# A change to a kernel

A Trainium2 kernel in Tile for eight cores. Each change is traced through the code before it is run; then its result is given, and at the end why.

## The inputs

From the reference program:

~~~python
kernel_name = 'mk_xattn_ffn_d1_seqx_r8_b61e9e'
~~~

The reference program's inputs, by name, type and shape, before any split over the cores:

~~~text
x: bfloat16 [64, 128, 128]
ctx_1024: bfloat16 [64, 120, 128]
L0_xattn_wq: bfloat16 [128, 128]
L0_xattn_bq: bfloat16 [128]
L0_xattn_wk: bfloat16 [128, 128]
L0_xattn_bk: bfloat16 [128]
L0_xattn_wv: bfloat16 [128, 128]
L0_xattn_bv: bfloat16 [128]
L0_xattn_wo: bfloat16 [128, 128]
L0_xattn_bo: bfloat16 [128]
L0_ffn_gate_w: bfloat16 [8, 128]
L0_ffn_expert_bias: bfloat16 [8]
L0_ffn_w1: bfloat16 [8, 128, 352]
L0_ffn_w2: bfloat16 [8, 352, 128]
L0_ffn_w3: bfloat16 [8, 128, 352]
~~~

## The kernel

This version passes the check below. Lines that stand in the diff are not repeated here, as marked.

~~~python
import concourse.bass as bass
import concourse.tile as tile
from concourse import mybir
from concourse.masks import make_identity
F32 = mybir.dt.float32
BF16 = mybir.dt.bfloat16
I32 = mybir.dt.int32
U32 = mybir.dt.uint32
ALU = mybir.AluOpType
ACTF = mybir.ActivationFunctionType
AX = mybir.AxisListType
_AXES = ("core_a", "core_b", "hbm")
def input_shard_spec():
    return {"x": (_AXES, None, None), "ctx_1024": (_AXES, None, None)}
def kernel(tc, ins, outs):
    nc = tc.nc
    S, K, D, H, E, HID = 128, 120, 128, 16, 8, 352
    G = 4
    HP = 384
    W = 258
    out = outs[0]
    with (
        tc.sbuf_pool(name="const", bufs=1) as const,
        tc.sbuf_pool(name="work", bufs=4) as work,
        tc.sbuf_pool(name="probs", bufs=4) as probs,
        tc.psum_pool(name="ps_s", bufs=2) as ps_s,
        tc.psum_pool(name="ps", bufs=3) as ps,
        tc.psum_pool(name="ps_o", bufs=1) as ps_o,
        tc.sbuf_pool(name="moe", bufs=8) as moe,
    ):
        xv = ins["x"].rearrange("(g b) s d -> g (b s) d", g=G).rearrange("g (p i) d -> p g i d", i=2)
        cv = ins["ctx_1024"].rearrange("(g b) s d -> g (b s) d", g=G).rearrange("g (p i) d -> p g i d", i=2)
        xt = const.tile([S, G, 2, D], BF16, name="xt")
        ct = const.tile([K, G, 2, D], BF16, name="ct")
        wraw = const.tile([D, 4, D], BF16, name="wraw")
        brows = const.tile([1, 4, D], BF16, name="brows")
        gw = const.tile([E, D], BF16, name="gw")
        ebias = const.tile([128, E], F32, name="ebias")
        eb8 = const.tile([E, E], BF16, name="eb8")
        ebc = const.tile([E, 1], BF16, name="ebc")
        w1 = const.tile([D, E, HP], BF16, name="w1")
        w3 = const.tile([D, E, HP], BF16, name="w3")
        w2 = const.tile([128, E, 3, D], BF16, name="w2")
        nc.sync.dma_start(out=xt[:, 0], in_=xv[:, 0])
        nc.scalar.dma_start(out=ct[:, 0], in_=cv[:, 0])
        nc.sync.dma_start(out=wraw[:, 0, :], in_=ins["L0_xattn_wq"][:, :])
        nc.scalar.dma_start(out=wraw[:, 1, :], in_=ins["L0_xattn_wk"][:, :])
        nc.sync.dma_start(out=brows[:, 0, :], in_=ins["L0_xattn_bq"][:].unsqueeze(0))
        nc.scalar.dma_start(out=brows[:, 1, :], in_=ins["L0_xattn_bk"][:].unsqueeze(0))
        nc.sync.dma_start(out=eb8[:], in_=ins["L0_ffn_expert_bias"][:].partition_broadcast(E))
        nc.sync.dma_start(out=ebc[:], in_=ins["L0_ffn_expert_bias"][:].unsqueeze(1))
        nc.sync.dma_start(out=wraw[:, 2, :], in_=ins["L0_xattn_wv"][:, :])
        nc.sync.dma_start(out=xt[:, 1:4], in_=xv[:, 1:4])
        nc.sync.dma_start(out=ct[:, 1:4], in_=cv[:, 1:4])
        nc.sync.dma_start(out=wraw[:, 3, :], in_=ins["L0_xattn_wo"][:, :])
# ... lines 56 to 107 stand in the diff
                one = bass.ds(e, 1)
                nc.sync.dma_start(out=w1[:, p : p + 1, 0:HID], in_=ins["L0_ffn_w1"][one].rearrange("e d h -> d e h"))
                nc.sync.dma_start(out=w3[:, p : p + 1, 0:HID], in_=ins["L0_ffn_w3"][one].rearrange("e d h -> d e h"))
                w2e = ins["L0_ffn_w2"][one]
                nc.sync.dma_start(
# ... lines 113 to 282 stand in the diff
            top = work.tile([S, C, 8], F32, name="top")
            idx = work.tile([S, C, 8], U32, name="idx")
            for c in range(C):
                nc.vector.max(top[:, c, :], sb[:, c, :])
            for c in range(C):
                nc.vector.max_index(idx[:, c, :], top[:, c, :], sb[:, c, :])
# ... lines 289 to 314 stand in the diff
        def shaped(ap, e, c):
            v = ap[:, 0:W] if e < 4 else ap[:, W - 1 :: -1]
            return v.shape_from_register(shp[(c % 4) * 8 + e])
        T = [dict() for _ in range(8)]
        def onehot(c):
            g, i = c // 2, c % 2
            O = T[c]["O"] = moe.tile([S, 2, 256], BF16, name="O")
            x2s = T[c]["x2s"] = moe.tile([S, 2, D], BF16, name="x2s")
            nc.gpsimd.tensor_tensor(
                x2s[:],
                x2[g][:, i, :].unsqueeze(1).to_broadcast([S, 2, D]),
                sel_s[c // 4][:, c % 4, :].unsqueeze(2).to_broadcast([S, 2, D]),
                ALU.mult,
            )
            for j in range(2):
                nc.vector.tensor_scalar(O[:, j, :], io256[:], pos[c // 4][:, c % 4, j : j + 1], None, ALU.is_equal)
        def gather(c):
            O, x2s = T[c]["O"], T[c]["x2s"]
            xp = ps.tile([D, 256], F32, name="xp", tag="p")
            for j in range(2):
                nc.tensor.matmul(xp[:], x2s[:, j, :], O[:, j, :], start=(j == 0), stop=(j == 1))
            nc.scalar.copy(xs_b[c][:, 1 : W - 1], xp[:])
        def scatter_matrix(c):
            O = T[c]["O"]
            sp = ps.tile([128, 2, S], F32, name="scp", tag="p")
            for k in range(2):
                for j in range(2):
                    nc.tensor.matmul(sp[:, k, :], O[:, j, 128 * k : 128 * k + 128], ident[:], start=(j == 0), stop=(j == 1))
            Sm = T[c]["Sm"] = moe.tile([128, 2, S], BF16, name="Sm")
            nc.vector.tensor_copy(Sm[:], sp[:])
        def widths(c):
            nc.tensor.load(pe_regs, wid[c // 4][0:1, c % 4, :])
            for q in range(2):
                step = 1 if q == 0 else -1
                nc.tensor.move_shape(
                    [shp[(c % 4) * 8 + 4 * q + k] for k in range(4)], [[(step, pe_regs[4 * q + k])] for k in range(4)]
                )
        def up(c, t):
            hp = T[c][t] = ps_s.tile([128, 2, 512], F32, name="hp", tag="sp")
            for k, w in enumerate((w1, w3)):
                for e in ORDER:
                    nc.tensor.matmul(
                        shaped(hp[:, k], e, c), w[:, e, 128 * t : 128 * t + 128], shaped(xs_b[c], e, c),
                        start=True, stop=True, skip_group_check=True,
                    )
        def silu(c, t):
            a = T[c]["a", t] = moe.tile([128, 256], BF16, name="a")
            return nc.scalar.activation(a[:], T[c][t][:, 0, 1 : W - 1], ACTF.Silu)
        def mul(c, t):
            nc.vector.tensor_tensor(hT_b[c][:, t, 1 : W - 1], T[c]["a", t][:], T[c][t][:, 1, 1 : W - 1], ALU.mult)
        def down(c):
            yp = T[c]["yp"] = ps_o.tile([D, 512], F32, name="yp", tag="op")
            for e in ORDER:
                for t in range(3):
                    nc.tensor.matmul(
                        shaped(yp, e, c), w2[:, e, t, :], shaped(hT_b[c][:, t], e, c),
                        start=(t == 0), stop=(t == 2), skip_group_check=True,
                    )
        def y_rows(c):
            yT = T[c]["yT"] = moe.tile([D, 256], BF16, name="yT")
            nc.scalar.copy(yT[:], T[c]["yp"][:, 1 : W - 1])
        def y_transpose(c):
            ytp = ps.tile([128, 2, D], BF16, name="ytp", tag="p")
            for k in range(2):
                nc.tensor.transpose(ytp[:, k, :], T[c]["yT"][:, 128 * k : 128 * k + 128], ident[:])
            y = T[c]["y"] = moe.tile([128, 2, D], BF16, name="y")
            nc.vector.tensor_copy(y[:], ytp[:])
        def combine(c):
            g, i = c // 2, c % 2
            rp = ps.tile([S, D], F32, name="rp", tag="p")
# ... lines 385 to 467 stand in the diff
~~~

## The check

Each version is built for the chip and then run in the instruction-level simulator with its race detector on. The run must end, and the outputs must be finite and agree with the reference within bounds. A version can fail by a data race, a semaphore race, a deadlock, NaN or inf, wrong values, a read of memory that it has not written, or a refusal by the build. The simulator fills memory that was never written with NaN and refuses most reads of bytes that still belong to an earlier tile. Tile gives a tile its slot at its first write; tiles of one tag take their slots in the order in which the code first writes them, while other ready work may be reordered; a deadlock over slots is found when the kernel is built.

## Change 1, to the kernel above

~~~diff
--- before.py
+++ after.py
@@ -56,52 +56,101 @@
         nc.sync.dma_start(out=brows[:, 2, :], in_=ins["L0_xattn_bv"][:].unsqueeze(0))
         nc.sync.dma_start(out=brows[:, 3, :], in_=ins["L0_xattn_bo"][:].unsqueeze(0))
         nc.sync.dma_start(out=gw[:], in_=ins["L0_ffn_gate_w"][:, :])
-        nc.scalar.preload_act_table(ACTF.Exp)
         nhalf = const.tile([128, 8], F32, name="nhalf")
-        nc.vector.memset(nhalf[:], -0.5)
         ones1 = const.tile([1, 128], BF16, name="ones1")
-        nc.vector.memset(ones1[:], 1.0)
         ones = const.tile([128, 128], BF16, name="ones")
-        nc.vector.memset(ones[:], 1.0)
         ident = const.tile([128, 128], BF16, name="ident")
-        make_identity(nc, ident[:])
         mask4 = const.tile([128, 4], F32, name="mask4")
-        nc.vector.tensor_reduce(
-            mask4[:], ident[:].rearrange("p (g j d) -> p j g d", g=4, j=4), axis=AX.XY, op=ALU.add
-        )
         va = [const.tile([K, 2, H, 9], BF16, name=f"va{g}") for g in range(G)]
-        for g in range(G):
-            nc.vector.memset(va[g][:, :, :, 8:9], 1.0)
         permT = const.tile([E, E], BF16, name="permT")
         order_i = const.tile([1, E], I32, name="order_i")
         ebb = const.tile([E, 128], BF16, name="ebb")
-        def expert_order():
-            lt = const.tile([E, E], F32, name="lt")
+        lt = const.tile([E, E], F32, name="lt")
+        ecol = const.tile([E, 1], F32, name="ecol")
+        ecb = const.tile([E, 1], BF16, name="ecb")
+        place = const.tile([E, E], F32, name="place")
+        own = const.tile([E, 1], F32, name="own")
+        gt = const.tile([E, E], F32, name="gt")
+        eq = const.tile([E, E], F32, name="eq")
+        rank = const.tile([E, 1], F32, name="rank")
+        wT = [const.tile([D, D], BF16, name=f"wT{i}") for i in range(4)]
+        bias_f = const.tile([D, 2], F32, name="bias_f")
+        gT = const.tile([D, E], BF16, name="gT")
+        xtb = const.tile([S, 2 * G, D], F32, name="xtb")
+        bb = const.tile([S, D], F32, name="bb")
+        brow = const.tile([1, D], BF16, name="brow")
+        bvb = const.tile([D, 1], BF16, name="bvb")
+        xh = [const.tile([S, 2, D], BF16, name=f"xh{g}") for g in range(G)]
+        qm = [const.tile([D, 4, 2, S], BF16, name=f"qm{g}") for g in range(G)]
+        kT = [const.tile([D, 2, K], BF16, name=f"kT{g}") for g in range(G)]
+        x1 = [const.tile([S, 2, D], F32, name=f"x1_{g}") for g in range(G)]
+        x2 = [const.tile([S, 2, D], BF16, name=f"x2_{g}") for g in range(G)]
+        x2T = [const.tile([D, 2, S], BF16, name=f"x2T_{g}") for g in range(G)]
+        tri = const.tile([128, 128], BF16, name="tri")
+        io8 = const.tile([128, E], F32, name="io8")
+        io256 = const.tile([128, 256], BF16, name="io256")
+        xs_b = [const.tile([D, W], BF16, name=f"xs{c}") for c in range(8)]
+        hT_b = [const.tile([128, 3, W], BF16, name=f"hT{c}") for c in range(8)]
+        pos = [const.tile([S, 4, 2], F32, name=f"pos{h}") for h in range(2)]
+        sel_s = [const.tile([S, 4, 2], F32, name=f"sel{h}") for h in range(2)]
+        wid = [const.tile([1, 4, 8], I32, name=f"wid{h}") for h in range(2)]
+        res = [const.tile([S, 2, D], BF16, name=f"res{g}") for g in range(G)]
+        every = [const.tile([S, 8, 2 * D], BF16, name=f"every{g}") for g in range(G)]
+        ov = out.rearrange("(r g b) s d -> r g (b s) d", r=8, g=G).rearrange("r g (p i) d -> p g r (i d)", i=2)
+        sc = 1.0 / (8.0 ** 0.5)
+        steps = []
+        def at(t, fn, *args):
+            steps.append((t, len(steps), fn, args))
+        def dve(t, name, *args, **kw):
+            at(t, lambda: getattr(nc.vector, name)(*args, **kw))
+        def pool(t, name, *args, **kw):
+            at(t, lambda: getattr(nc.gpsimd, name)(*args, **kw))
+        nc.scalar.preload_act_table(ACTF.Exp)
+        dve(8.6, "memset", nhalf[:], -0.5)
+        dve(8.6, "memset", ones1[:], 1.0)
+        dve(8.6, "memset", ones[:], 1.0)
+        for g in range(G):
+            dve(8.7, "memset", va[g][:, :, :, 8:9], 1.0)
+        at(8.6, lambda: make_identity(nc, ident[:]))
+        dve(11.6, "tensor_reduce", mask4[:], ident[:].rearrange("p (g j d) -> p j g d", g=4, j=4), axis=AX.XY, op=ALU.add)
+        def late_constants():
+            kw = dict(channel_multiplier=0, allow_small_or_imprecise_dtypes=True)
             nc.gpsimd.memset(lt[:], 1.0)
             nc.gpsimd.affine_select(
                 out=lt[:], in_=lt[:], compare_op=ALU.is_gt, fill=0.0, base=0, pattern=[[-1, E]], channel_multiplier=1
             )
-            ecol = const.tile([E, 1], F32, name="ecol")
             nc.gpsimd.iota(ecol[:], pattern=[[0, 1]], base=0, channel_multiplier=1, allow_small_or_imprecise_dtypes=True)
-            ecb = const.tile([E, 1], BF16, name="ecb")
+            nc.gpsimd.iota(place[:, 0:4], pattern=[[-2, 4]], base=6, **kw)
+            nc.gpsimd.iota(place[:, 4:8], pattern=[[2, 4]], base=1, **kw)
+        def later_constants():
+            kw = dict(channel_multiplier=0, allow_small_or_imprecise_dtypes=True)
+            nc.gpsimd.memset(tri[:], 1.0)
+            nc.gpsimd.affine_select(
+                out=tri[:], in_=tri[:], compare_op=ALU.is_gt, fill=0.0, base=0, pattern=[[1, 128]], channel_multiplier=-1
+            )
+            nc.gpsimd.iota(io8[:], pattern=[[1, E]], base=0, **kw)
+            nc.gpsimd.iota(io256[:], pattern=[[1, 256]], base=0, **kw)
+            nc.gpsimd.memset(w1[:, :, HID:HP], 0.0)
+            nc.gpsimd.memset(w3[:, :, HID:HP], 0.0)
+            nc.gpsimd.memset(w2[96:128, :, 2, :], 0.0)
+            for c in range(8):
+                nc.gpsimd.memset(xs_b[c][:, 0 : W : W - 1], 0.0)
+                nc.gpsimd.memset(hT_b[c][:, :, 0 : W : W - 1], 0.0)
+        at(12.9, late_constants)
+        at(23.0, later_constants)
+        def expert_order():
             nc.vector.tensor_copy(ecb[:], ecol[:])
-            place = const.tile([E, E], F32, name="place")
-            nc.gpsimd.iota(place[:, 0:4], pattern=[[-2, 4]], base=6, channel_multiplier=0, allow_small_or_imprecise_dtypes=True)
-            nc.gpsimd.iota(place[:, 4:8], pattern=[[2, 4]], base=1, channel_multiplier=0, allow_small_or_imprecise_dtypes=True)
-            own = const.tile([E, 1], F32, name="own")
             nc.vector.tensor_copy(own[:], ebc[:])
-            gt = const.tile([E, E], F32, name="gt")
             nc.vector.tensor_scalar(gt[:], eb8[:], own[:], None, ALU.is_gt)
-            eq = const.tile([E, E], F32, name="eq")
             nc.vector.scalar_tensor_tensor(eq[:], eb8[:], own[:], lt[:], ALU.is_equal, ALU.mult)
             nc.vector.tensor_tensor(gt[:], gt[:], eq[:], ALU.add)
-            rank = const.tile([E, 1], F32, name="rank")
             nc.vector.tensor_reduce(rank[:], gt[:], axis=AX.X, op=ALU.add)
             nc.vector.tensor_scalar(permT[:], place[:], rank[:], None, ALU.is_equal)
             nc.vector.tensor_copy(ebb[:], ebc[:].to_broadcast([E, 128]))
-            orp = ps_o.tile([1, E], F32, name="orp", tag="op")
-            nc.tensor.matmul(orp[:], ecb[:], permT[:], start=True, stop=True)
-            nc.vector.tensor_copy(order_i[:], orp[:])
+        X = {}
+        def order_mm():
+            X["orp"] = ps.tile([1, E], F32, name="orp", tag="p")
+            nc.tensor.matmul(X["orp"][:], ecb[:], permT[:], start=True, stop=True)
         def expert_loads():
             for p in (3, 4, 2, 5, 1, 6, 0, 7):
                 e = nc.sync.value_load(order_i[0:1, p : p + 1], min_val=0, max_val=E - 1)
@@ -113,170 +162,212 @@
                     out=w2[:, p, 0:2, :], in_=w2e[:, 0:256, :].rearrange("e (t h) d -> h (e t) d", t=2)
                 )
                 nc.sync.dma_start(out=w2[:96, p : p + 1, 2, :], in_=w2e[:, 256:HID, :].rearrange("e h d -> h e d"))
-        def layernorm(src, dst, nm, eng=nc.vector):
-            st = work.tile([128, 2, 6], F32, name="st_" + nm)
-            mv = work.tile([128, 2, 2], F32, name="mv_" + nm)
-            rs = work.tile([128, 2], F32, name="rs_" + nm)
+        at(15.45, expert_order)
+        at(17.6, order_mm)
+        at(17.8, lambda: nc.vector.tensor_copy(order_i[:], X["orp"][:]))
+        at(17.9, expert_loads)
+        def weight_pe(i):
+            X["wtp", i] = ps.tile([D, D], BF16, name="wtp", tag="p")
+            nc.tensor.transpose(X["wtp", i][:], wraw[:, i, :], ident[:])
+        def weight(i, t, eng):
+            at(t, weight_pe, i)
+            at(t + 0.4, lambda: eng(wT[i][:], X["wtp", i][:]))
+        def bias_pe():
+            X["bp"] = ps.tile([D, 2], F32, name="bp", tag="p")
+            for i in range(2):
+                nc.tensor.matmul(X["bp"][:, i : i + 1], brows[:, i, :], ones1[:, 0:1], start=True, stop=True)
+        weight(1, 12.4, nc.scalar.copy)
+        at(12.5, bias_pe)
+        at(12.7, lambda: nc.vector.tensor_copy(bias_f[:], X["bp"][:]))
+        weight(0, 12.55, nc.vector.tensor_copy)
+        weight(2, 14.0, nc.scalar.copy)
+        weight(3, 21.0, nc.scalar.copy)
+        def gate_pe():
+            X["gtp"] = ps.tile([D, 2, E], F32, name="gtp", tag="p")
+            nc.tensor.matmul(X["gtp"][:, 0, :], gw[:], permT[:], start=True, stop=True)
+            nc.tensor.matmul(X["gtp"][:, 1, :], ebb[:], permT[:], start=True, stop=True)
+        def gate_dve():
+            nc.vector.tensor_copy(gT[:], X["gtp"][:, 0, :])
+            nc.vector.tensor_copy(ebias[:], X["gtp"][:, 1, :])
+        def bv_pe():
+            X["bvp"] = ps.tile([D, 1], F32, name="bvp", tag="p")
+            nc.tensor.matmul(X["bvp"][:], brows[:, 2, :], ones1[:, 0:1], start=True, stop=True)
+        def br_pe():
+            X["brp"] = ps.tile([1, D], F32, name="brp", tag="p")
+            nc.tensor.matmul(X["brp"][:], bvb[:], wT[3][:], start=True, stop=True)
+        def bb_pe():
+            X["bbp"] = ps.tile([S, D], F32, name="bbp", tag="p")
+            nc.tensor.matmul(X["bbp"][:], ones1[:], brow[:], start=True, stop=True)
+        def residual(g):
+            xf = xt[:].rearrange("p g i d -> p (g i) d")
+            nc.gpsimd.tensor_tensor(
+                xtb[:, 2 * g : 2 * g + 2], xf[:, 2 * g : 2 * g + 2], bb[:].unsqueeze(1).to_broadcast([S, 2, D]), ALU.add
+            )
+        at(27.5, gate_pe)
+        at(27.8, gate_dve)
+        at(20.9, bv_pe)
+        at(21.1, lambda: nc.vector.tensor_copy(bvb[:], X["bvp"][:]))
+        at(21.7, br_pe)
+        at(21.9, lambda: nc.vector.tensor_tensor(brow[:], X["brp"][:], brows[:, 3, :], ALU.add))
+        at(22.2, bb_pe)
+        at(22.4, lambda: nc.vector.tensor_copy(bb[:], X["bbp"][:]))
+        for g in range(G):
+            at(22.7 + (0, 0.1, 6, 7)[g], residual, g)
+        def norm_stats(key, src):
+            st = work.tile([128, 2, 6], F32, name="st")
+            mv = X["mv", key] = work.tile([128, 2, 2], F32, name="mv")
+            rs = X["rs", key] = work.tile([128, 2], F32, name="rs")
             for i in range(2):
                 nc.vector.bn_stats(st[:, i, :], src[:, i, :])
+            for i in range(2):
                 nc.vector.bn_aggr(mv[:, i, :], st[:, i, :])
             nc.vector.tensor_scalar(rs[:], mv[:, :, 1], 1e-5, None, ALU.add)
+        def norm_pow(key):
+            rs = X["rs", key]
             nc.gpsimd.tensor_tensor(rs[:], rs[:], nhalf[:, 0:2], ALU.pow)
+        def norm_apply(key, src, dst, eng):
+            mv, rs = X["mv", key], X["rs", key]
             for i in range(2):
                 eng.tensor_scalar(dst[:, i, :], src[:, i, :], mv[:, i, 0:1], rs[:, i : i + 1], ALU.subtract, ALU.mult)
-        xh = [const.tile([S, 2, D], BF16, name=f"xh{g}") for g in range(G)]
-        layernorm(xt[:, 0], xh[0], "a")
-        wT = [const.tile([D, D], BF16, name=f"wT{i}") for i in range(4)]
-        def transpose_weight(i, evac):
-            wtp = ps.tile([D, D], BF16, name="wtp", tag="p")
-            nc.tensor.transpose(wtp[:], wraw[:, i, :], ident[:])
-            evac(wT[i][:], wtp[:])
-        bias_f = const.tile([D, 2], F32, name="bias_f")
-        transpose_weight(0, nc.vector.tensor_copy)
-        bp = ps_o.tile([D, 2], F32, name="bp", tag="op")
-        for i in range(2):
-            nc.tensor.matmul(bp[:, i : i + 1], brows[:, i, :], ones1[:, 0:1], start=True, stop=True)
-        nc.vector.tensor_copy(bias_f[:], bp[:])
-        transpose_weight(1, nc.scalar.copy)
-        transpose_weight(2, nc.scalar.copy)
-        gT = const.tile([D, E], BF16, name="gT")
-        xtb = const.tile([S, 2 * G, D], F32, name="xtb")
-        bb = const.tile([S, D], F32, name="bb")
-        brow = const.tile([1, D], BF16, name="brow")
-        bvb = const.tile([D, 1], BF16, name="bvb")
-        def late_weights():
-            transpose_weight(3, nc.scalar.copy)
-            gtp = ps.tile([D, E], F32, name="gtp", tag="p")
-            nc.tensor.matmul(gtp[:], gw[:], permT[:], start=True, stop=True)
-            nc.vector.tensor_copy(gT[:], gtp[:])
-            ebp = ps.tile([128, E], F32, name="ebp", tag="p")
-            nc.tensor.matmul(ebp[:], ebb[:], permT[:], start=True, stop=True)
-            nc.vector.tensor_copy(ebias[:], ebp[:])
-            bvp = ps.tile([D, 1], F32, name="bvp", tag="p")
-            nc.tensor.matmul(bvp[:], brows[:, 2, :], ones1[:, 0:1], start=True, stop=True)
-            nc.vector.tensor_copy(bvb[:], bvp[:])
-            brp = ps.tile([1, D], F32, name="brp", tag="p")
-            nc.tensor.matmul(brp[:], bvb[:], wT[3][:], start=True, stop=True)
-            nc.vector.tensor_tensor(brow[:], brp[:], brows[:, 3, :], ALU.add)
-            bbp = ps.tile([S, D], F32, name="bbp", tag="p")
-            nc.tensor.matmul(bbp[:], ones1[:], brow[:], start=True, stop=True)
-            nc.vector.tensor_copy(bb[:], bbp[:])
-            xf = xt[:].rearrange("p g i d -> p (g i) d")
-            for g in range(G):
-                nc.gpsimd.tensor_tensor(
-                    xtb[:, 2 * g : 2 * g + 2], xf[:, 2 * g : 2 * g + 2], bb[:].unsqueeze(1).to_broadcast([S, 2, D]), ALU.add
+        def ctx_pe(g):
+            X["ctp", g] = ps.tile([D, 2, S], BF16, name="ctp", tag="p")
+            for i in range(2):
+                nc.tensor.transpose(X["ctp", g][:, i, 0:K], ct[:, g, i, :], ident[:K, :K])
+        def ctx_act(g):
+            X["cT", g] = work.tile([D, 2, 2, 60], BF16, name="cT")
+            nc.scalar.copy(
+                X["cT", g][:].rearrange("d b i q -> d i b q"),
+                X["ctp", g][:, :, 0:K].rearrange("d i (b q) -> d i b q", b=2),
+            )
+        def k_pe(g):
+            X["kp", g] = ps.tile([D, 2, K], F32, name="kp", tag="p")
+            nc.tensor.matmul(X["kp", g][:], wT[1][:], X["cT", g][:], start=True, stop=True)
+        def k_act(g):
+            nc.scalar.activation(kT[g][:], X["kp", g][:], ACTF.Identity, bias=bias_f[:, 1:2])
+        def v_pe(g):
+            X["vp", g] = ps.tile([K, 2, D], F32, name="vp", tag="p")
+            for b in range(2):
+                nc.tensor.matmul(
+                    X["vp", g][:, b, :], X["cT", g][:, b].rearrange("d i q -> d (i q)"), wT[2][:], start=True, stop=True
                 )
-        qm = [const.tile([D, 4, 2, S], BF16, name=f"qm{g}") for g in range(G)]
-        kT = [const.tile([D, 2, K], BF16, name=f"kT{g}") for g in range(G)]
-        sc = 1.0 / (8.0 ** 0.5)
-        def project(g):
+        def v_act(g):
+            nc.scalar.copy(va[g][:, :, :, 0:8], X["vp", g][:].rearrange("k b (h d) -> k b h d", h=H))
+        def x_pe(g):
+            X["xtp", g] = ps.tile([D, 2, S], BF16, name="xtp", tag="p")
+            for i in range(2):
+                nc.tensor.transpose(X["xtp", g][:, i, :], xh[g][:, i, :], ident[:])
+        def x_dve(g):
+            X["xhT", g] = work.tile([D, 2, 2, 64], BF16, name="xhT")
+            nc.vector.tensor_copy(
+                X["xhT", g][:].rearrange("d b i q -> d i b q"), X["xtp", g][:].rearrange("d i (b q) -> d i b q", b=2)
+            )
+        def q_pe(g):
+            X["qp", g] = ps.tile([D, 2, S], F32, name="qp", tag="p")
+            nc.tensor.matmul(X["qp", g][:], wT[0][:], X["xhT", g][:], start=True, stop=True)
+        def q_dve(g):
+            X["qT", g] = work.tile([D, 2, S], BF16, name="qT")
+            nc.vector.tensor_scalar(X["qT", g][:], X["qp", g][:], bias_f[:, 0:1], sc, ALU.add, ALU.mult)
+        def q_mask(g):
+            for j in range(4):
+                nc.vector.tensor_scalar(qm[g][:, j], X["qT", g][:], mask4[:, j : j + 1], None, ALU.mult)
+        def norm1(g, t):
+            at(t, norm_stats, ("a", g), xt[:, g])
+            at(t + 0.8, norm_pow, ("a", g))
             if g:
-                layernorm(xt[:, g], xh[g], "a", nc.gpsimd)
-            tp2 = ps.tile([D, 2, S], BF16, name="ctp", tag="p")
-            for i in range(2):
-                nc.tensor.transpose(tp2[:, i, 0:K], ct[:, g, i, :], ident[:K, :K])
-            cT = work.tile([D, 2, 2, 60], BF16, name="cT")
-            nc.scalar.copy(
-                cT[:].rearrange("d b i q -> d i b q"), tp2[:, :, 0:K].rearrange("d i (b q) -> d i b q", b=2)
-            )
-            kp = ps.tile([D, 2, K], F32, name="kp", tag="p")
-            nc.tensor.matmul(kp[:], wT[1][:], cT[:], start=True, stop=True)
-            nc.scalar.activation(kT[g][:], kp[:], ACTF.Identity, bias=bias_f[:, 1:2])
-            tp = ps.tile([D, 2, S], BF16, name="xtp", tag="p")
-            for i in range(2):
-                nc.tensor.transpose(tp[:, i, :], xh[g][:, i, :], ident[:])
-            xhT = work.tile([D, 2, 2, 64], BF16, name="xhT")
-            nc.vector.tensor_copy(
-                xhT[:].rearrange("d b i q -> d i b q"), tp[:].rearrange("d i (b q) -> d i b q", b=2)
-            )
-            qp = ps.tile([D, 2, S], F32, name="qp", tag="p")
-            nc.tensor.matmul(qp[:], wT[0][:], xhT[:], start=True, stop=True)
-            qT = work.tile([D, 2, S], BF16, name="qT")
-            nc.vector.tensor_scalar(qT[:], qp[:], bias_f[:, 0:1], sc, ALU.add, ALU.mult)
-            for j in range(4):
-                nc.vector.tensor_scalar(qm[g][:, j], qT[:], mask4[:, j : j + 1], None, ALU.mult)
-            vp = ps.tile([K, 2, D], F32, name="vp", tag="p")
-            for b in range(2):
-                nc.tensor.matmul(vp[:, b, :], cT[:, b].rearrange("d i q -> d (i q)"), wT[2][:], start=True, stop=True)
-            nc.scalar.copy(va[g][:, :, :, 0:8], vp[:].rearrange("k b (h d) -> k b h d", h=H))
-        x1 = [const.tile([S, 2, D], F32, name=f"x1_{g}") for g in range(G)]
-        x2 = [const.tile([S, 2, D], BF16, name=f"x2_{g}") for g in range(G)]
-        x2T = [const.tile([D, 2, S], BF16, name=f"x2T_{g}") for g in range(G)]
-        last = {}
-        def attend(g, batches=(0, 1)):
-            if 0 in batches:
-                ops[g] = ps_o.tile([S, 2, H, 9], F32, name="op", tag="op")
-            op = ops[g]
-            for b in batches:
-                for half in range(2):
-                    sp = ps_s.tile([K, 2, 4, S], F32, name="sp")
-                    for g2 in range(2):
-                        r = 32 * (2 * half + g2)
-                        last["pe"] = nc.tensor.matmul(
-                            sp[:, g2], kT[g][r : r + 32, b, :], qm[g][r : r + 32, :, b, :], start=True, stop=True
-                        )
-                    pt = probs.tile([K, 2, 4, S], BF16, name="pt")
-                    last["act"] = nc.scalar.activation(pt[:], sp[:], ACTF.Exp)
-                    for g2 in range(2):
-                        for j in range(4):
-                            h = 4 * (2 * half + g2) + j
-                            nc.tensor.matmul(op[:, b, h, :], pt[:, g2, j, :], va[g][:, b, h, :], start=True, stop=True)
-        def finish(g, op):
+                at(t + 1.6, norm_apply, ("a", g), xt[:, g], xh[g], nc.gpsimd)
+            else:
+                at(t + 1.6, norm_apply, ("a", g), xt[:, g], xh[g], nc.vector)
+        def project(g, tk, tq):
+            at(tk, ctx_pe, g)
+            at(tk + 0.3, ctx_act, g)
+            at(tk + 0.75, k_pe, g)
+            at(tk + 1.7, v_pe, g)
+            at(tk + 1.1, k_act, g)
+            at(tk + 2.1, v_act, g)
+            at(tq, x_pe, g)
+            at(tq + 0.3, x_dve, g)
+            at(tq + 0.6, q_pe, g)
+            at(tq + 0.9, q_dve, g)
+            at(tq + 1.3, q_mask, g)
+        def score_pe(g, b, half):
+            sp = X["sp", g, b, half] = ps_s.tile([K, 2, 4, S], F32, name="sp")
+            for g2 in range(2):
+                r = 32 * (2 * half + g2)
+                nc.tensor.matmul(sp[:, g2], kT[g][r : r + 32, b, :], qm[g][r : r + 32, :, b, :], start=True, stop=True)
+        def score_act(g, b, half):
+            pt = X["pt", g, b, half] = probs.tile([K, 2, 4, S], BF16, name="pt")
+            nc.scalar.activation(pt[:], X["sp", g, b, half][:], ACTF.Exp)
+        def value_pe(g, b, half):
+            if b == 0 and half == 0:
+                X["op", g] = ps_o.tile([S, 2, H, 9], F32, name="op", tag="op")
+            pt = X["pt", g, b, half]
+            for g2 in range(2):
+                for j in range(4):
+                    h = 4 * (2 * half + g2) + j
+                    nc.tensor.matmul(X["op", g][:, b, h, :], pt[:, g2, j, :], va[g][:, b, h, :], start=True, stop=True)
+        def attend(n, t):
+            g, b, half = n // 4, (n // 2) % 2, n % 2
+            at(t - 0.6, score_pe, g, b, half)
+            at(t, score_act, g, b, half)
+            at(t + 1.05, value_pe, g, b, half)
+        def o_dve(g):
+            op = X["op", g]
             rc = work.tile([S, 2, H, 1], F32, name="rc")
             nc.vector.reciprocal(rc[:], op[:, :, :, 8:9])
-            on = work.tile([S, 2, H, 8], BF16, name="on")
-            nc.vector.tensor_tensor(on[:], op[:, :, :, 0:8], rc[:].to_broadcast([S, 2, H, 8]), ALU.mult)
-            otp = ps.tile([D, 2, S], BF16, name="otp", tag="p")
+            X["on", g] = work.tile([S, 2, H, 8], BF16, name="on")
+            nc.vector.tensor_tensor(X["on", g][:], op[:, :, :, 0:8], rc[:].to_broadcast([S, 2, H, 8]), ALU.mult)
+        def o_pe(g):
+            X["otp", g] = ps.tile([D, 2, S], BF16, name="otp", tag="p")
             for b in range(2):
-                nc.tensor.transpose(otp[:, b, :], on[:, b].rearrange("s h d -> s (h d)"), ident[:])
-            oT = work.tile([D, 2, 2, 64], BF16, name="oT")
+                nc.tensor.transpose(X["otp", g][:, b, :], X["on", g][:, b].rearrange("s h d -> s (h d)"), ident[:])
+        def oT_dve(g):
+            X["oT", g] = work.tile([D, 2, 2, 64], BF16, name="oT")
             nc.vector.tensor_copy(
-                oT[:].rearrange("d i b q -> d b i q"), otp[:].rearrange("d b (i q) -> d b i q", i=2)
-            )
-            ap_ = ps.tile([S, 2, D], F32, name="ap_", tag="p")
-            for i in range(2):
-                nc.tensor.matmul(ap_[:, i, :], oT[:, i].rearrange("d b q -> d (b q)"), wT[3][:], start=True, stop=True)
-            nc.vector.tensor_tensor(x1[g][:], ap_[:], xtb[:, 2 * g : 2 * g + 2], ALU.add)
-            layernorm(x1[g], x2[g], "b")
-            tp = ps.tile([D, 2, S], BF16, name="x2tp", tag="p")
-            for i in range(2):
-                nc.tensor.transpose(tp[:, i, :], x2[g][:, i, :], ident[:])
-            nc.vector.tensor_copy(x2T[g][:], tp[:])
-        tri = const.tile([128, 128], BF16, name="tri")
-        io8 = const.tile([128, E], F32, name="io8")
-        io256 = const.tile([128, 256], BF16, name="io256")
-        xs_b = [const.tile([D, W], BF16, name=f"xs{c}") for c in range(8)]
-        hT_b = [const.tile([128, 3, W], BF16, name=f"hT{c}") for c in range(8)]
-        def late_constants():
-            nc.gpsimd.memset(tri[:], 1.0)
-            nc.gpsimd.affine_select(
-                out=tri[:], in_=tri[:], compare_op=ALU.is_gt, fill=0.0, base=0, pattern=[[1, 128]], channel_multiplier=-1
-            )
-            nc.gpsimd.iota(io8[:], pattern=[[1, E]], base=0, channel_multiplier=0, allow_small_or_imprecise_dtypes=True)
-            nc.gpsimd.iota(io256[:], pattern=[[1, 256]], base=0, channel_multiplier=0, allow_small_or_imprecise_dtypes=True)
-            nc.gpsimd.memset(w1[:, :, HID:HP], 0.0)
-            nc.gpsimd.memset(w3[:, :, HID:HP], 0.0)
-            nc.gpsimd.memset(w2[96:128, :, 2, :], 0.0)
-            for c in range(8):
-                nc.gpsimd.memset(xs_b[c][:, 0 : W : W - 1], 0.0)
-                nc.gpsimd.memset(hT_b[c][:, :, 0 : W : W - 1], 0.0)
-        pos = [const.tile([S, 4, 2], F32, name=f"pos{h}") for h in range(2)]
-        sel_s = [const.tile([S, 4, 2], F32, name=f"sel{h}") for h in range(2)]
-        wid = [const.tile([1, 4, 8], I32, name=f"wid{h}") for h in range(2)]
-        def route(h):
-            C = 4
-            lp = ps.tile([S, C, E], F32, name="lp", tag="p")
+                X["oT", g][:].rearrange("d i b q -> d b i q"), X["otp", g][:].rearrange("d b (i q) -> d b i q", i=2)
+            )
+        def wo_pe(g):
+            X["ap", g] = ps.tile([S, 2, D], F32, name="ap_", tag="p")
+            for i in range(2):
+                nc.tensor.matmul(
+                    X["ap", g][:, i, :], X["oT", g][:, i].rearrange("d b q -> d (b q)"), wT[3][:], start=True, stop=True
+                )
+        def x1_dve(g):
+            nc.vector.tensor_tensor(x1[g][:], X["ap", g][:], xtb[:, 2 * g : 2 * g + 2], ALU.add)
+        def x2_pe(g):
+            X["x2tp", g] = ps.tile([D, 2, S], BF16, name="x2tp", tag="p")
+            for i in range(2):
+                nc.tensor.transpose(X["x2tp", g][:, i, :], x2[g][:, i, :], ident[:])
+        def x2_dve(g):
+            nc.vector.tensor_copy(x2T[g][:], X["x2tp", g][:])
+        def finish(g, t):
+            at(t, o_dve, g)
+            at(t + 0.9, o_pe, g)
+            at(t + 1.2, oT_dve, g)
+            at(t + 1.5, wo_pe, g)
+            at(t + 1.9, x1_dve, g)
+            at(t + 2.4, norm_stats, ("b", g), x1[g])
+            at(t + 3.1, norm_pow, ("b", g))
+            at(t + 3.9, norm_apply, ("b", g), x1[g], x2[g], nc.vector)
+            at(t + 4.5, x2_pe, g)
+            at(t + 4.9, x2_dve, g)
+        C = 4
+        def gate_logits(h):
+            X["lp", h] = ps.tile([S, C, E], F32, name="lp", tag="p")
             for c in range(C):
-                nc.tensor.matmul(lp[:, c, :], x2T[2 * h + c // 2][:, c % 2, :], gT[:], start=True, stop=True)
+                nc.tensor.matmul(X["lp", h][:, c, :], x2T[2 * h + c // 2][:, c % 2, :], gT[:], start=True, stop=True)
+        def gate_max(h):
             mx = work.tile([S, C, 1], F32, name="mx")
-            nc.vector.tensor_reduce(mx[:], lp[:], axis=AX.X, op=ALU.max)
-            le = work.tile([S, C, E], F32, name="le")
-            nc.vector.tensor_tensor(le[:], lp[:], mx[:].to_broadcast([S, C, E]), ALU.subtract)
-            nc.scalar.activation(le[:], le[:], ACTF.Exp)
+            nc.vector.tensor_reduce(mx[:], X["lp", h][:], axis=AX.X, op=ALU.max)
+            X["le", h] = work.tile([S, C, E], F32, name="le")
+            nc.vector.tensor_tensor(X["le", h][:], X["lp", h][:], mx[:].to_broadcast([S, C, E]), ALU.subtract)
+        def gate_exp(h):
+            nc.scalar.activation(X["le", h][:], X["le", h][:], ACTF.Exp)
+        def gate_top(h):
+            le = X["le", h]
             sm = work.tile([S, C, 1], F32, name="sm")
             nc.vector.tensor_reduce(sm[:], le[:], axis=AX.X, op=ALU.add)
             nc.vector.reciprocal(sm[:], sm[:])
-            scr = work.tile([S, C, 1, E], F32, name="scr")
+            scr = X["scr", h] = work.tile([S, C, 1, E], F32, name="scr")
             nc.vector.tensor_tensor(scr[:, :, 0, :], le[:], sm[:].to_broadcast([S, C, E]), ALU.mult)
             sb = work.tile([S, C, E], F32, name="sb")
             nc.vector.tensor_tensor(sb[:], scr[:, :, 0, :], ebias[:].unsqueeze(1).to_broadcast([S, C, E]), ALU.add)
@@ -289,26 +380,38 @@
             idf = work.tile([S, C, 2, 1], F32, name="idf")
             nc.vector.tensor_copy(idf[:, :, :, 0], idx[:, :, 0:2])
             iob = io8[:].unsqueeze(1).unsqueeze(1).to_broadcast([S, C, 2, E])
-            M = work.tile([S, C, 2, E], BF16, name="M")
+            L = X["L", h] = work.tile([S, C, 2, E], BF16, name="L")
+            nc.vector.tensor_tensor(L[:], iob, idf[:].to_broadcast([S, C, 2, E]), ALU.is_gt)
+            M = X["M", h] = work.tile([S, C, 2, E], BF16, name="M")
             nc.vector.tensor_tensor(M[:], iob, idf[:].to_broadcast([S, C, 2, E]), ALU.is_equal)
-            L = work.tile([S, C, 2, E], BF16, name="L")
-            nc.vector.tensor_tensor(L[:], iob, idf[:].to_broadcast([S, C, 2, E]), ALU.is_gt)
-            pp = ps.tile([S, C, E], F32, name="pp", tag="p")
-            st = ps.tile([S, C, E], F32, name="stp", tag="p")
+        def gate_count(h):
+            M, L = X["M", h], X["L", h]
+            pp = X["pp", h] = ps.tile([S, 2, C, E], F32, name="pp", tag="p")
             for j in range(2):
-                nc.tensor.matmul(st[:], ones[:], L[:, :, j, :], start=(j == 0), stop=(j == 1))
+                nc.tensor.matmul(pp[:, 1], ones[:], L[:, :, j, :], start=(j == 0), stop=(j == 1))
             for j in range(2):
-                nc.tensor.matmul(pp[:], ones[:], L[:, :, j, :], start=(j == 0), stop=False)
+                nc.tensor.matmul(pp[:, 0], ones[:], L[:, :, j, :], start=(j == 0), stop=False)
             for j in range(2):
-                nc.tensor.matmul(pp[:], tri[:], M[:, :, j, :], start=False, stop=(j == 1))
-            nc.vector.tensor_scalar(wid[h][:, :, 0:4], st[0:1, :, 1:5], 1.0, None, ALU.add)
-            nc.vector.tensor_scalar(wid[h][:, :, 4:8], st[0:1, :, 4:8], -1.0, 257.0, ALU.mult, ALU.add)
+                nc.tensor.matmul(pp[:, 0], tri[:], M[:, :, j, :], start=False, stop=(j == 1))
+        def gate_score(h):
+            tmp2 = work.tile([S, C, 2, E], F32, name="tmp2")
+            nc.vector.tensor_tensor(tmp2[:], X["M", h][:], X["scr", h][:].to_broadcast([S, C, 2, E]), ALU.mult)
+            nc.vector.tensor_reduce(sel_s[h][:].unsqueeze(3), tmp2[:], axis=AX.X, op=ALU.add)
+        def gate_place(h):
+            pp = X["pp", h]
             tmp = work.tile([S, C, 2, E], F32, name="tmp")
-            nc.vector.tensor_tensor(tmp[:], M[:], pp[:].unsqueeze(2).to_broadcast([S, C, 2, E]), ALU.mult)
+            nc.vector.tensor_tensor(tmp[:], X["M", h][:], pp[:, 0].unsqueeze(2).to_broadcast([S, C, 2, E]), ALU.mult)
             nc.vector.tensor_reduce(pos[h][:].unsqueeze(3), tmp[:], axis=AX.X, op=ALU.add)
-            tmp2 = work.tile([S, C, 2, E], F32, name="tmp2")
-            nc.vector.tensor_tensor(tmp2[:], M[:], scr[:].to_broadcast([S, C, 2, E]), ALU.mult)
-            nc.vector.tensor_reduce(sel_s[h][:].unsqueeze(3), tmp2[:], axis=AX.X, op=ALU.add)
+            nc.vector.tensor_scalar(wid[h][:, :, 0:4], pp[0:1, 1, :, 1:5], 1.0, None, ALU.add)
+            nc.vector.tensor_scalar(wid[h][:, :, 4:8], pp[0:1, 1, :, 4:8], -1.0, 257.0, ALU.mult, ALU.add)
+        def route(h, t):
+            at(t, gate_logits, h)
+            at(t + 0.2, gate_max, h)
+            at(t + 0.6, gate_exp, h)
+            at(t + 0.8, gate_top, h)
+            at(t + 3.0, gate_count, h)
+            at(t + 3.05, gate_score, h)
+            at(t + 3.3, gate_place, h)
         pe_regs = [nc.tensor.alloc_register(f"wreg{i}") for i in range(8)]
         shp = [nc.tensor.shape_register(i) for i in range(32)]
         ORDER = (3, 2, 1, 0, 4, 5, 6, 7)
@@ -385,83 +488,56 @@
             for k in range(2):
                 nc.tensor.matmul(rp[:], T[c]["Sm"][:, k, :], T[c]["y"][:, k, :], start=(k == 0), stop=(k == 1))
             nc.vector.tensor_tensor(res[g][:, i, :], rp[:], x1[g][:, i, :], ALU.add)
-        res = [const.tile([S, 2, D], BF16, name=f"res{g}") for g in range(G)]
-        ops = {}
-        with tc.block(schedule_with_timeline_sim=True):
-            project(0)
-            attend(0, (0,))
-            project(1)
-            expert_order()
-            expert_loads()
-            attend(0, (1,))
-            late_weights()
-            project(2)
-            attend(1, (0,))
-            late_constants()
-            finish(0, ops[0])
-            attend(1, (1,))
-            project(3)
-            attend(2, (0,))
-            finish(1, ops[1])
-            attend(2, (1,))
-            route(0)
-            attend(3, (0,))
-            attend(3, (1,))
-            finish(2, ops[2])
-            onehot(0)
-            onehot(1)
-            finish(3, ops[3])
-            gather(0)
-            scatter_matrix(0)
-            gather(1)
-            scatter_matrix(1)
-            route(1)
-            with tc.manual_schedule(
-                engines={mybir.EngineType.PE, mybir.EngineType.Activation, mybir.EngineType.DVE, mybir.EngineType.Pool}
-            ):
-                widths(0)
-                widths(1)
-                onehot(2)
-                for c in range(9):
-                    if c < 8:
-                        up(c, 0)
-                        s_ = silu(c, 0)
-                        if c == 0:
-                            tc.add_manual_dep(
-                                s_.ins, last["act"].ins.name,
-                                mybir.DependencyInfo(mybir.DependencyClass.NoSync, mybir.DependencyReason.DATA),
-                                reason="one table switch",
-                            )
-                        mul(c, 0)
-                    if c:
-                        down(c - 1)
-                        y_rows(c - 1)
-                    if c < 8:
-                        up(c, 1)
-                        silu(c, 1)
-                    if c:
-                        y_transpose(c - 1)
-                    if c < 8:
-                        mul(c, 1)
-                    if c + 2 < 8:
-                        scatter_matrix(c + 2)
-                    if c < 8:
-                        up(c, 2)
-                        silu(c, 2)
-                        mul(c, 2)
-                    if c:
-                        combine(c - 1)
-                    if c + 2 < 8:
-                        gather(c + 2)
-                        widths(c + 2)
-                    if c + 3 < 8:
-                        onehot(c + 3)
-        ov = out.rearrange("(r g b) s d -> r g (b s) d", r=8, g=G).rearrange("r g (p i) d -> p g r (i d)", i=2)
-        every = [const.tile([S, 8, 2 * D], BF16, name=f"every{g}") for g in range(G)]
-        with tc.collective(replica_groups=[list(range(8))], shared_outs=[t[:] for t in every], sems=G) as cc:
-            for g in range(G):
+        norm1(0, 10.9)
+        project(0, 13.0, 13.3)
+        norm1(1, 15.9)
+        norm1(2, 16.6)
+        norm1(3, 18.7)
+        project(1, 14.9, 17.9)
+        project(2, 20.4, 21.4)
+        project(3, 25.0, 25.4)
+        for n in range(16):
+            attend(n, 15.9 + 4.6 * (n // 4) + 1.12 * (n % 4))
+        finish(0, 21.5)
+        finish(1, 26.6)
+        finish(2, 31.0)
+        route(0, 32.3)
+        finish(3, 35.4)
+        route(1, 40.5)
+        cc_ = tc.collective(replica_groups=[list(range(8))], shared_outs=[t[:] for t in every], sems=G)
+        with cc_ as cc:
+            def send(g):
                 cc.remote_dma_broadcast_einops(
                     every[g][:], res[g][:].rearrange("s i d -> s (i d)"), remote_sem=cc.sems[g], repeat="R p f -> S p R f"
                 )
                 cc.wait_inc(cc.sems[g], 16, acquire=[every[g][:]])
                 nc.sync.dma_start(out=ov[:, g], in_=every[g][:])
+            M0, PER = 37.0, 4.0
+            for c in range(8):
+                t = M0 + PER * c
+                if c < 2:
+                    at(36.0 + 0.3 * c, onehot, c)
+                    at(36.4 + 0.3 * c, gather, c)
+                    at(36.5 + 0.3 * c, scatter_matrix, c)
+                    at(36.6 + 0.3 * c, widths, c)
+                else:
+                    at({2: 37.3, 3: 38.6, 4: 44.3}.get(c, t - 3 * PER + 0.2), onehot, c)
+                    at(t - 2 * PER + 2.3, scatter_matrix, c)
+                    at(t - 2 * PER + 3.6, gather, c)
+                    at(t - 2 * PER + 3.7, widths, c)
+                for k in range(3):
+                    u = t + (0, 1.7, 2.6)[k]
+                    at(u, up, c, k)
+                    at(u + 0.7, silu, c, k)
+                    at(u + 1.1, mul, c, k)
+                at(t + PER + 0.7, down, c)
+                at(t + PER + 1.75, y_rows, c)
+                at(t + PER + 2.25, y_transpose, c)
+                at(t + PER + 3.5, combine, c)
+                if c % 2:
+                    at(t + PER + 3.6, send, c // 2)
+            with tc.manual_schedule(
+                engines={mybir.EngineType.PE, mybir.EngineType.Activation, mybir.EngineType.DVE, mybir.EngineType.Pool}
+            ):
+                for _, _, fn, args in sorted(steps, key=lambda s: s[:2]):
+                    fn(*args)
~~~

### Trace

**Step 1, the hunks in order.**
- Hunk 1 moves the constant tiles to the top. It adds `steps`, `at`, `dve` and `pool`, and delays memsets, identity, `mask4`, `late_constants` and `later_constants`. `orp` moves from `ps_o` to `ps` tag "p".
- Hunk 2 splits weights, norms, projection, attention, finish and routing into pieces keyed by time. `gtp` and `ebp` become one tile `gtp` [D, 2, E].
- Hunk 3 puts `stp` and `pp` in one tile [S, 2, C, E] and splits the routing.
- Hunk 4 replaces the timeline block by sorted steps under one `manual_schedule` on four engines, inside the collective. It sends each group once its odd `c` is done.

**Step 2, closures and sort.** `sorted(steps, key=lambda s: s[:2])` uses (t, index), which is unique, so functions are never compared. Is a loop variable captured late? The lambdas in `weight` bind parameters, and the loops pass `g` and `c` through `*args`. `dve` evaluates its operands at the call. Nothing is captured late.

**Step 3, written before read, early part.** `nhalf` is set at 8.6 and read by `norm_pow` at 11.7. The identity at 8.6 precedes `mask4` at 11.6 and the transpose at 12.4. `late_constants` at 12.9 writes `lt`, `ecol` and `place`; `expert_order` at 15.45 reads them. `order_mm` is at 17.6, the `order_i` copy at 17.8, the loads at 17.9. `bias_f` is at 12.7, before `k_act(0)` at 14.1 and `q_dve(0)` at 14.2.
For g=0, `xh` is written at 12.5 and read at 13.3; `qm` at 14.6 and `kT` at 14.1 precede the first score at 15.3; `va` at 15.1 precedes `value_pe` at 16.95. For g=1, `xh` 17.5 precedes `x_pe` 17.9, and `qm` 19.2 precedes score 19.9. For g=3, `qm` 26.7 precedes score 29.1.

**Step 4, the bias chain and late part.** `bvb` 21.1 and `wT[3]` 21.4 precede `br_pe` 21.7; `brow` 21.9 precedes `bb_pe` 22.2; `bb` 22.4 precedes residuals at 22.7, 22.8, 28.7 and 29.7. Their readers `x1_dve` stand at 23.4, 28.5, 32.9 and 37.3.
`gT` and `ebias` at 27.8 precede `route(0)` at 32.3, which needs `x2T[1]` from 31.5. `pos[0]`, `wid[0]` at 35.6 and `sel_s[0]` at 35.35 precede `onehot(0)` 36.0 and `widths(0)` 36.6. `route(1)` at 40.5 needs `x2T[3]` from 40.3; its place step at 43.8 precedes `onehot(4)` at 44.3. Edge columns of `xs_b` and `hT_b`, and the weight padding, are set at 23.0, long before `up(0, 0)` at 37.0. No reader precedes its writer.

**Step 5, three slots of tag "p".** A deadlock needs a PE write waiting for a reader that itself stands behind later PE work. First trips: `wtp1` 12.4 (read 12.8), `bp` 12.5 (12.7), `wtp0` 12.55 (12.95); `ctp0` 13.0, `xtp0` 13.3 and `kp0` 13.75 come after all three readers. Dense middle: `ctp2` 20.4 (20.7), `bvp` 20.9 (21.1), `wtp3` 21.0 (21.4), `kp2` 21.15, `xtp2` 21.4, `brp` 21.7, `qp2` 22.0, `vp2` 22.1, `bbp` 22.2, `otp0` 22.4. Each follows the reader three tiles back; the closest is `otp0` after `q_dve` at 22.3. Around the handover: `pp0` 35.3 (35.6), `x2tp2` 35.5 (35.9), `otp3` 36.3 (36.6), `xp0` 36.4, `scp0` 36.5, `xp1` 36.7. The last follows `oT_dve(3)` at 36.6. Later gather, scatter, transpose and combine emit their reader in the same function.

**Step 6, the one slot of tag "op".** Here the order does invert. `value_pe(2,0,0)` comes at 25.1 + 1.05 = 26.15, yet `o_dve(1)`, which reads the old tile, comes at 26.6. Does this close a cycle? PE stops at 26.15. DVE before 26.6 has `q_dve(3)` at 26.3 and `x2_dve(0)` at 26.4, whose PE producers stand at 26.0; `o_dve(1)` needs values finished at 24.91. DVE therefore reaches it without later PE work, and the slot frees.
For the next group, `value_pe(3,0,0)` at 30.75 waits for `o_dve(2)` at 31.0. `norm_apply` at 30.5 is earlier DVE work and depends on Pool at 29.7; `x2_dve(1)`, which needs PE at 31.1, is at 31.5, after it. The wait crosses engines one way only. The first handover, 21.55 after 21.5, is direct. `yp(0)` at 41.7 follows `o_dve(3)`; each later `down` is 4.0 apart with `y_rows` 1.05 after its own.

**Step 7, tag "sp".** Score n follows the Exp of n-2 (n=2: 17.54 after 15.9). `hp` is written at t, t+1.7 and t+2.6, released 1.1 later; `up(0,2)` at 39.6 follows `mul(0,0)` at 38.1 and `up(1,0)` at 41.0 follows 39.8. Banks: two tiles of two, plus three, plus one, is eight.

**Step 8, combined PSUM tiles.** A start clears bits, not data, over the bank, as the Trainium skill's PSUM page says. In `gate_count` the `pp[:, 1]` group stops before `pp[:, 0]` starts, and the latter is not interrupted. `gtp` holds two single matmuls on disjoint columns. Neither sum is lost. The DVE instructions on `pp` pair it with SBUF operands only, so at most one input is in PSUM.

**Step 9, shape registers and work slots.** `widths(4)` at 48.7 rewrites entries last used by `down(0)` at 41.7; `widths(5)` at 52.7 follows `down(1)` at 45.7. `mv` and `rs` have four slots: the fifth use at 23.9 follows the apply at 12.5. The `moe` tiles `O`, `x2s`, `Sm`, `yT` and `y` fill their eight slots once, and `a` recycles its eight long after their readers.

**Step 10, the sends.** `send(0)` is at 41 + 7.6 = 48.6, after `combine(1)` at 48.5; the last is at 76.6 after 76.5. Each has its own `cc.sems[g]`, its `every[g]`, and the same wait of 16 before the output DMA. All cores use the same order, so an early wait on one engine is met by peers that reach the same send without later data. How the collective helper places its instructions inside the manual order is not printed, and the Trainium skill does not say.

**Step 11, weighing.** No printed line gives an early read, a lost sum or a cycle. The riskiest access is the single "op" slot, written by `value_pe` ahead of the previous tile's `o_dve`; `at(t, o_dve, g)`, standing on DVE ahead of anything that needs the blocked PE work, closes it. The forecast is a pass, with the slot order and the collective inside the manual schedule as the remaining doubt, a deadlock being the likeliest failure.

Verdict before the run: it passes the check (chance of passing: 74 in 100).

### Result

The version passed the check.

## Why change 1 passed

A near version read memory that it had not written, or went out of bounds:

~~~text
concourse.bass_interp.WorkerFailure: Worker process crashed during simulation: 1 (exit code 1), 2 (exit code 1), 3 (exit code 1), 4 (exit code 1), 5 (exit code 1), 6 (exit code 1), 7 (exit code 1), 8 (exit code 1)
Worker 1 raised RuntimeError: Attempt to read data for sbuf tensor wT2_163 (id: 39) accessed memory that's uninitialized
(The other workers' errors are in this exception's `raised`, and on stderr.)
~~~

From that version to this one:

~~~diff
--- before.py
+++ after.py
@@ -282,7 +282,7 @@
             at(tk + 0.3, ctx_act, g)
             at(tk + 0.75, k_pe, g)
-            at(tk + 0.8, v_pe, g)
+            at(tk + 1.7, v_pe, g)
             at(tk + 1.1, k_act, g)
-            at(tk + 1.15, v_act, g)
+            at(tk + 2.1, v_act, g)
             at(tq, x_pe, g)
             at(tq + 0.3, x_dve, g)
@@ -522,5 +522,5 @@
                     at(36.6 + 0.3 * c, widths, c)
                 else:
-                    at(t - 2 * PER + 0.2 - (PER if c > 2 else 0) + (2 if c == 4 else 0), onehot, c)
+                    at({2: 37.3, 3: 38.6, 4: 44.3}.get(c, t - 3 * PER + 0.2), onehot, c)
                     at(t - 2 * PER + 2.3, scatter_matrix, c)
                     at(t - 2 * PER + 3.6, gather, c)
~~~

The new steps are emitted in sorted order, so a producer stamped later than its consumer is emitted after it. The tight place is the value weight of group 0. `weight(2, 14.0, nc.scalar.copy)` transposes at 14.0 and writes `wT[2]` at 14.4. `project(0, 13.0, 13.3)` places `v_pe` by `at(tk + 1.7, v_pe, g)` at 14.7, after that write.

The near version had `at(tk + 0.8, v_pe, g)`, which is 13.8. That matmul read a single-buffer tile whose only write came at 14.4. The message names `wT2_163` as uninitialized, which pins this pair. Groups 1 to 3 read it later and were safe in both.

The near version also put `onehot(4)` at 43.2, before `gate_score(1)` at 43.55 writes `sel_s[1]` and `gate_place(1)` at 43.8 writes `pos[1]`. Its message does not reach this second early read, so that alone is not run. Here 44.3 follows both.

The rule comes from the code and the message: dependencies follow the order of emission, so a read emitted before its tile's only write has no producer to wait for.

The trace in hindsight. The forecast was right. Steps 3 and 4 decided it by comparing writer and reader times, and step 4 did close `onehot(4)` at 44.3 against 43.8. The pair that failed in the near version was missed: neither step compares `wT[2]` at 14.4 with `v_pe(0)` at 14.7, so "No reader precedes its writer" was true but not fully shown.

Step 10 is false in "the last is at 76.6 after 76.5": for `c` = 7, t is 65, so the send is at 72.6 and `combine(7)` at 72.5.

The pass settles for the simulator the open doubts on the "op" slot order and on the collective inside the manual order, which step 10 left unseen. It settles nothing about a chip.

To carry over. When a kernel's emission is re-sorted by hand-set times, compute for every tile the time of its write and of its earliest reader, weights evacuated from PSUM and per-half routing tiles included, and compare the pairs with the smallest margin first.
